# A change to a kernel

A Trainium2 kernel in Tile. Each change is traced through the code before it is run; then its result is given, and at the end why.

## The inputs

From the reference program:

~~~python
kernel_name = 'mk_gnn_preln_d1_gnn_r8_ca77dd'
_drawn_inputs = setup_inputs
def setup_inputs(seed: int=0):
    np.random.seed(seed)
    _w = jnp.asarray
    def _rec_inputs():
        import jax
        import jax.numpy as jnp
        _gk = jax.random.key(seed)
        x = -0.000202 + 1 * jax.random.normal(jax.random.fold_in(_gk, 1), (6250, 128), jnp.float32)
        src = jax.random.randint(jax.random.fold_in(_gk, 2), (200000,), 0, 6250, jnp.int32)
        dst = jnp.minimum((6250 * jax.random.uniform(jax.random.fold_in(_gk, 3), (200000,)) ** 2.0).astype(jnp.int32), 49999)
        _o = jnp.argsort(dst, stable=True)
        src = src[_o]
        dst = dst[_o]
        edge_attr_20 = jax.random.uniform(jax.random.fold_in(_gk, 11), (200000, 20), jnp.float32, 0.0, 1)
        edge_weight1 = jax.random.uniform(jax.random.fold_in(_gk, 13), (200000, 1), jnp.float32, 0.0, 1)
        return (x, src, dst, edge_attr_20, edge_weight1)
    x, src, dst, edge_attr_20, edge_weight1 = _rec_inputs()
    def _L0_gnn_setup():
        import jax, jax.numpy as jnp
        import numpy as np
        N_ATOMS = 6250
        N_PAIRS = 200000
        F = 128
        NF = 128
        RBF = 20
        LOG2 = float(np.log(2.0))
        def shifted_softplus(x):
            return jax.nn.softplus(x) - LOG2
        key = jax.random.key(seed)
        ks = jax.random.split(key, 12)
        inv = lambda n: 1.0 / np.sqrt(n)
        return {'atomic_embedding': jax.random.normal(ks[0], (N_ATOMS, F), jnp.float32), 'pair_indices': jax.random.randint(ks[1], (2, N_PAIRS), 0, N_ATOMS, jnp.int32), 'f_ij': jax.random.uniform(ks[2], (N_PAIRS, RBF), jnp.float32), 'f_ij_cutoff': jax.random.uniform(ks[3], (N_PAIRS, 1), jnp.float32), 'W_in': jax.random.normal(ks[4], (F, NF), jnp.float32) * inv(F), 'W_f1': jax.random.normal(ks[5], (RBF, NF), jnp.float32) * inv(RBF), 'b_f1': jnp.zeros((NF,), jnp.float32), 'W_f2': jax.random.normal(ks[6], (NF, NF), jnp.float32) * inv(NF), 'b_f2': jnp.zeros((NF,), jnp.float32), 'W_o1': jax.random.normal(ks[7], (NF, F), jnp.float32) * inv(NF), 'b_o1': jnp.zeros((F,), jnp.float32), 'W_o2': jax.random.normal(ks[8], (F, F), jnp.float32) * inv(F), 'b_o2': jnp.zeros((F,), jnp.float32)}
    _L0_gnn_all = _L0_gnn_setup()
    _L0_gnn_in = {k: v for k, v in _L0_gnn_all.items() if k in ('W_in', 'W_f1', 'b_f1', 'W_f2', 'b_f2', 'W_o1', 'b_o1', 'W_o2', 'b_o2')}
    del _L0_gnn_all
    return {'x': x, 'src': src, 'dst': dst, 'edge_attr_20': edge_attr_20, 'edge_weight1': edge_weight1, 'L0_gnn_W_in': _L0_gnn_in['W_in'], 'L0_gnn_W_f1': _L0_gnn_in['W_f1'], 'L0_gnn_b_f1': _L0_gnn_in['b_f1'], 'L0_gnn_W_f2': _L0_gnn_in['W_f2'], 'L0_gnn_b_f2': _L0_gnn_in['b_f2'], 'L0_gnn_W_o1': _L0_gnn_in['W_o1'], 'L0_gnn_b_o1': _L0_gnn_in['b_o1'], 'L0_gnn_W_o2': _L0_gnn_in['W_o2'], 'L0_gnn_b_o2': _L0_gnn_in['b_o2']}
def setup_inputs(seed=0):
    import zlib
    import numpy as np
    out = dict(_drawn_inputs(seed))
    spreads = {'L0_gnn_b_f1': (0.0, 0.1),
     'L0_gnn_b_f2': (0.0, 0.1),
     'L0_gnn_b_o1': (0.0, 0.1),
     'L0_gnn_b_o2': (0.0, 0.1)}
    factors = {}
    for name, (base, spread) in spreads.items():
        noise = np.random.default_rng([zlib.crc32(name.encode()), seed]).standard_normal(out[name].shape)
        drawn = base * np.exp(spread * noise) if base else spread * noise
        out[name] = jnp.asarray(drawn.astype(out[name].dtype))
    for name, factor in factors.items():
        out[name] = (out[name] * factor).astype(out[name].dtype)
    return out
~~~

## The kernel

This version passes the check below. Parts that the changes do not touch are left out, as marked.

~~~python
from contextlib import ExitStack
import concourse.bass as bass
import concourse.tile as tile
# ... lines 4 to 9 stand in the diff
F16 = mybir.dt.float16
AF = mybir.ActivationFunctionType
ALU = mybir.AluOpType
AX = mybir.AxisListType
PSUM = bass.MemoryType.PSUM
DRAM = bass.MemoryType.DRAM
SP = mybir.EngineType.SP
EPS = 1e-5
P = 128
SC = 1024
SEG = 512
GRP = 16
CAP = 32
OVC = 64
SLOTS = GRP * CAP + OVC
MP0 = 8
MPGAPS = (2, 2, 2, 3)
MPEND = 0
RND = 8
EXTRA = 0
RKQ = 8
UOFF = (2, 6)
SW = 16
LEARLY = 8
LLATE = 16
LCAP = 7
PW = 387
MW = 388
PREP_GAP = 9
TAIL_AHEAD = 5
WIN = 21
WSEG = 256
HB = 64
NR = 3 * WIN
NACC = 4
FPARTS = ((0, 3), (3, 2), (5, 1))
CQ = 16
EARLY_N = 256
ZMAX = 60.0
@with_exitstack
def tile_gnn(ctx: ExitStack, tc: tile.TileContext, x, fB, cT, srcT, srcr, dstr, win_, wf1, wf2, bias, bo1c, wo1,
             wo2, consts, ident, cmap, out, n_edges):
    nc = tc.nc
    N = out.shape[0]
    NP = x.shape[0]
    NB, RB, BE = fB.shape
    EP = NB * BE
    KF = 6 * RB
    K1 = KF + 3
    FE = RB * BE // P
    NSC = EP // SC
    HALF = NSC // 2
    spread = big(NSC)
    NCH = -(-n_edges // P)
    NQ = -(-NCH // 4)
    NPT = NP // P
    groups = node_groups(NP)
    tgroups = [(g * 512, min(4, (NP - g * 512) // P)) for g in range(-(-NP // 512))]
    NG = len(groups)
    caps = base_caps(NP, NSC)
    ACC_R = NP + P
    GN = NP // GRP
    ZR = 10 if ACC_R % 10 == 0 else 1
    ZL = 3
    K1_END, K2_END, K3_END = 2, 8, 140
    Z2, Z3 = [0,0,1,1,2,2,3,3,4,4], [5+2*j for j in range(10)]
    mpq = sorted_quads(NQ)
    mpi = {q: n for n, q in enumerate(mpq)}
    units = unit_its(mpq)
    splain = [q for q in range(NQ) if q not in mpi]
    plain = {q: n for n, q in enumerate(splain)}
    NS = len(splain)
    LB, LE = listed(NS) if spread else (0, 0)
    CE = min(128, EP // P) if spread else EP // P
    CB = min(4 * NS + 64, EP // P) if spread else 0
    lend = splain[LE - 1] if LE else 0
    scat = [0] * (NQ + 60)
    for q in splain:
        scat[q + (2 if LB <= plain[q] < LE else 4)] += min(4, NCH - 4 * q)
    NW = (LE - LB) // SW
# ... lines 90 to 97 left out
    cp = ctx.enter_context(tc.tile_pool(name="cp", bufs=1))
# ... lines 99 to 102 left out
    sp_ = edge.enter_context(tc.tile_pool(name="sp", bufs=4))
    ps = edge.enter_context(tc.tile_pool(name="ps", bufs=2, space=PSUM))
    accs = []
    for k in range(NACC):
        a_ = dp.tile([ACC_R + LR, P], F32, name=f"acc{k}")
        accs.append(a_)
# ... lines 109 to 129 left out
    wo1_sb = cp.tile([P, P], F32, name="wo1_sb")
# ... lines 131 to 143 left out
    for i in range(2):
        mo_ = cp.tile([P, 132], F32, name=f"mo{i}")
        mos.append(mo_)
# ... lines 147 to 166 left out
    def prep_stat(g):
# ... lines 168 to 175 left out
        nc.vector.tensor_scalar(var[:, :T], mv[:, :T, 1], EPS, None, op0=ALU.add)
# ... lines 177 to 183 left out
    def prep_norm(g):
# ... lines 185 to 189 left out
        nc.vector.tensor_scalar(rs[:, :T], rs[:, :T], -0.5, 1.5, op0=ALU.mult, op1=ALU.add)
        nc.vector.tensor_tensor(rs[:, :T], rs[:, :T], r0[:, :T], op=ALU.mult)
        xn = wk.tile([P, 2, P], F32, tag="rm", name="xn", bufs=1)
        for t in range(T):
            nc.vector.tensor_scalar(xn[:, t], x_sb[:, o // P + t], pst[g]["mv"][:, t, 0:1], rs[:, t:t + 1],
                                    op0=ALU.subtract, op1=ALU.mult)
# ... lines 196 to 213 left out
    def prep_x1(g):
        T = groups[g][1]
        x3 = wk.tile([P, 2, 3, P], BF16, tag="x3", name="x3", bufs=1)
        nc.scalar.copy(x3[:, :T, 0], pst[g]["xs"][:, :T])
        pst[g]["x3"] = x3
    def prep_rm(g):
        T = groups[g][1]
        rm = wk.tile([P, 2, P], F32, tag="rm", name="rm", bufs=1)
        nc.vector.tensor_tensor(rm[:, :T], pst[g]["xs"][:, :T], pst[g]["x3"][:, :T, 0], op=ALU.subtract)
        pst[g]["rm"] = rm
    def prep_x2(g):
        T = groups[g][1]
        nc.scalar.copy(pst[g]["x3"][:, :T, 1], pst[g]["rm"][:, :T])
    def prep_x3(g):
# ... lines 228 to 230 left out
        nc.vector.tensor_tensor(x3[:, :T, 2], pst[g]["rm"][:, :T], x3[:, :T, 1], op=ALU.subtract)
# ... lines 232 to 241 left out
    def fb_1(b):
        f3 = wk.tile([P, 3, FE], BF16, tag="f3", name="f3", bufs=2)
        nc.scalar.copy(f3[:, 0], fst[b]["f"])
        fst[b]["f3"] = f3
    def fb_2(b):
        nc.vector.tensor_reduce(fmax[:, b:b + 1], fst[b]["f"], axis=AX.X, op=ALU.max, apply_absolute_value=True)
        fr = wk.tile([P, FE], F32, tag="fr", name="fr", bufs=1)
        nc.vector.tensor_tensor(fr, fst[b]["f"], fst[b]["f3"][:, 0], op=ALU.subtract)
        fst[b]["fr"] = fr
    def fb_3(b):
        nc.scalar.copy(fst[b]["f3"][:, 1], fst[b]["fr"])
    def fb_4(b):
        f3 = fst[b]["f3"]
        nc.vector.tensor_tensor(f3[:, 2], fst[b]["fr"], f3[:, 1], op=ALU.subtract)
# ... lines 256 to 290 left out
    def s1_oh(q):
        if q % 2 == 0:
            rb = loads[q // 2][1]
            oh = wk.tile([P, 512], BF16, tag="oh", name="oh")
            v = slice(0, min(2, NQ - q) * HB)
            nc.vector.tensor_scalar(oh[v], rb[v], rowid[v], None, op0=ALU.is_equal)
            late["oh"] = oh
        st[q]["oh"] = late["oh"]
# ... lines 299 to 343 left out
    def l_scan(w):
        dup = lst["dup", w]
        j = sp_.tile([P, 4 * SW], F32, tag="lj", name="lj", bufs=1)
        nc.vector.tensor_tensor_scan(j, dup, dup, 0.0, op0=ALU.add, op1=ALU.max)
# ... lines 348 to 356 left out
    def l_index(w):
        n0 = 4 * (LB + SW * w)
        dup, j, pre = lst.pop(("dup", w)), lst.pop(("j", w)), lst.pop(("pre", w))[:, 0:1]
        row = sp_.tile([P, 4 * SW], F32, tag="lrow", name="lrow", bufs=1)
        nc.vector.tensor_scalar(row, j, pre, None, op0=ALU.add)
        oh = sp_.tile([P, P + LCAP + 1], BF16, tag="loh", name="loh", bufs=1)
        nc.vector.tensor_scalar(oh[:, :P + LCAP], iotl, pre, None, op0=ALU.is_equal)
        bad = sp_.tile([P, 4 * SW], F32, tag="lbad", name="lbad", bufs=1)
        nc.vector.tensor_scalar(bad, row, float(P), None, op0=ALU.is_gt)
        nc.vector.scalar_tensor_tensor(bad, j, float(LCAP), bad, op0=ALU.is_gt, op1=ALU.max)
        nc.vector.tensor_scalar(row, row, float(l_base(w) - 1), None, op0=ALU.add)
        nc.vector.scalar_tensor_tensor(j, row, trash, bad, op0=ALU.subtract, op1=ALU.mult)
        nc.vector.tensor_tensor(row, row, j, op=ALU.subtract)
        nc.vector.tensor_tensor(row, row, dup, op=ALU.mult)
# ... lines 371 to 373 left out
        lst["ji", w], lst["oh", w] = ji, oh
    def l_id(w):
# ... lines 376 to 382 left out
        two = sp_.tile([P, LCAP, 2], BF16, tag="ltwo", name="ltwo", bufs=1)
        nc.vector.tensor_copy(two[:, :, 0], own)
        nc.vector.tensor_tensor(two[:, :, 1], own, two[:, :, 0], op=ALU.subtract)
        lst["two", w] = two
    def l_place(w):
        t = ps.tile([P, 512], F32, tag="B", name="lid", bufs=4)
        oh, two = lst.pop(("oh", w)), lst.pop(("two", w))
        for k in range(LCAP):
            o = LCAP - 1 - k
            nc.tensor.matmul(t[:, 0:2], oh[:, o:o + P], two[:, k], start=(k == 0), stop=(k == LCAP - 1))
        lst["lid", w] = t
    def l_take(w):
        nc.vector.tensor_reduce(idl[:, w:w + 1], lst.pop(("lid", w))[:, 0:2], axis=AX.X, op=ALU.add)
# ... lines 396 to 417 left out
    def l_copy(j):
        s = sp_.tile([P, 132], F32, tag="os", name="os", bufs=4)
        nc.scalar.copy(s[:, :P + 1], mp["L", j].pop("sum")[:, :P + 1])
        mp["L", j]["os"] = s
    def l_ji(j):
        jd = sp_.tile([P, 2], F32, tag="ojd", name="ojd", bufs=3)
        nc.vector.tensor_scalar(jd[:, 0:1], idl[:, j:j + 1], trash, None, op0=ALU.subtract)
# ... lines 425 to 429 left out
    def s2_pe_x(q):
# ... lines 431 to 437 left out
        for c in range(4):
            nc.tensor.matmul(xg[:, c, :], st[q]["oh"][a:a + NR, c * P:(c + 1) * P], wn[a:a + NR, c // 2, :],
# ... lines 440 to 460 left out
    def s3_pe(q):
# ... lines 462 to 465 left out
        for h in range(2):
# ... lines 467 to 470 left out
            st[q]["p"].append(pp)
    def s3_copy(q, h):
# ... lines 473 to 476 left out
        nc.scalar.copy(st[q]["s"][:, 2 * h:2 * h + 2, :129], st[q]["p"][h][:, :, :129])
    def s3_idx(q):
# ... lines 479 to 483 left out
        if late.get("jg") != g:
# ... lines 485 to 487 left out
            nc.vector.tensor_scalar(late["jd"][:, :n16], srcT_sb[:, 16 * g:16 * g + n16], trash, None,
                                    op0=ALU.subtract)
# ... lines 490 to 510 left out
    def scatter(s, ji, rows=ACC_R):
        k = acc_of(sc_n[0])
        sc_n[0] += 1
        nc.gpsimd.indirect_dma_start(out=accs[k][:rows, :], out_offset=bass.IndirectOffsetOnAxis(ap=ji, axis=0), in_=s,
                                     in_offset=None, compute_op=ALU.add)
    rk = {}
    mp = {}
    def rank_group(r):
# ... lines 519 to 528 left out
        nc.vector.tensor_tensor(G[:, :nc4], ge[:, :nc4, :GRP], ge[:, :nc4, 1:], op=ALU.subtract)
        cnt = wk.tile([P, 4 * RKQ], F32, tag="cnt", name="cnt", bufs=1)
        nc.vector.tensor_reduce(cnt[:, :nc4], ge[:, :nc4, 1:GRP], axis=AX.X, op=ALU.add)
        loc = wk.tile([P, 4 * RKQ], F32, tag="loc", name="loc", bufs=1)
        nc.vector.scalar_tensor_tensor(loc[:, :nc4], cnt[:, :nc4], float(-GN), srcf, op0=ALU.mult, op1=ALU.add)
        ext = wk.tile([P, 4 * RKQ, 3], BF16, tag="ext", name="ext")
        nc.vector.memset(ext[:, :, 0], 0.0)
        nc.vector.tensor_scalar(ext[:, :nc4, 1], loc[:, :nc4], float(-(GN // 2)), None, op0=ALU.add)
# ... lines 537 to 550 left out
    def rank_own(r):
# ... lines 552 to 556 left out
        nc.vector.tensor_reduce(rank, pr, axis=AX.X, op=ALU.add)
# ... lines 558 to 564 left out
    def rank_slot(r):
# ... lines 566 to 569 left out
        nc.vector.scalar_tensor_tensor(a, rk[r]["cnt"], float(CAP), rk[r]["rank"], op0=ALU.mult, op1=ALU.add)
        t = wk.tile([P, 4 * RKQ], F32, tag="rt", name="rt", bufs=1)
        tn = t[:, :n]
        nc.vector.scalar_tensor_tensor(tn, po, float(GRP * CAP), a, op0=ALU.add, op1=ALU.subtract)
        nc.vector.tensor_tensor(tn, tn, ov, op=ALU.mult)
        nc.vector.tensor_tensor(a, a, tn, op=ALU.add)
        nc.vector.scalar_tensor_tensor(tn, po, float(OVC), ov, op0=ALU.is_ge, op1=ALU.mult)
        pos = wk.tile([P, 4 * RKQ], F32, tag="pos", name="pos")
        nc.vector.scalar_tensor_tensor(pos[:, :n], tn, 4096.0, a, op0=ALU.mult, op1=ALU.add)
# ... lines 579 to 590 left out
    def part_new(q):
        mp.setdefault(q, {})["pt"] = wk.tile([P, 4, PW], F32, tag="pt", name="pt")
        return mp[q]["pt"]
    def part_rem(q, k):
        pt = mp[q]["pt"]
        a = pt[:, :, (k - 1) * P:k * P]
        nc.vector.tensor_tensor(pt[:, :, k * P:(k + 1) * P], a, high(a), op=ALU.subtract)
        if k == 2:
            del st[q]
    def part_ext(q):
        r, j = divmod(mpi[q], RKQ)
        nc.scalar.copy(mp[q]["pt"][:, :, 3 * P:PW], rk[r]["ext"][:, 4 * j:4 * j + 4])
    def permute(q, s):
        t = ps.tile([P, 512], F32, tag="B", name="pq", bufs=4)
        for c in range(4):
            nc.tensor.matmul(t[:, :PW], mp[q]["pm"][:, c, s * P:(s + 1) * P], high(mp[q]["pt"][:, c:c + 1, :PW])[:, 0],
                             start=(c == 0), stop=(c == 3))
        mp[q]["q", s] = t
    def perm_out(q, s):
        mp[q]["ms", s] = wk.tile([P, MW], BF16, tag=f"ms{s}", name="mst", bufs=RND + max(EXTRA, 2 * s))
        nc.scalar.copy(mp[q]["ms", s][:, :PW], mp[q].pop(("q", s))[:, :PW])
    def over_pe(q):
# ... lines 613 to 615 left out
        for c in range(4):
            w = mp[q]["pm"][:, c, GRP * CAP:]
            pt = high(mp[q]["pt"][:, c:c + 1])[:, 0]
            nc.tensor.matmul(o[:, :P + 3], w, pt[:, 2 * P:PW], start=(c == 0), stop=False)
            nc.tensor.matmul(o[:, :P], w, pt[:, P:2 * P], start=False, stop=False)
            nc.tensor.matmul(o[:, :P], w, pt[:, :P], start=False, stop=(c == 3))
        mp[q]["po"] = t
    def over_out(q):
        h = mpi[q] % 2 * OVC
        mo = mos[mpi[q] // 2 % 2]
        nc.scalar.copy(mo[h:h + OVC, :P + 3], mp[q].pop("po")[h:h + OVC, :P + 3])
    def over_none(q):
        nc.vector.memset(mos[mpi[q] // 2 % 2][OVC:, :P + 3], 0.0)
    def over_idx(q):
        mo = mos[mpi[q] // 2 % 2]
        so = sp_.tile([P, 1], F32, tag="ovs", name="ovs", bufs=3)
        nc.vector.scalar_tensor_tensor(so, mo[:, P + 2:P + 3], float(GN), mo[:, P + 1:P + 2], op0=ALU.mult, op1=ALU.add)
# ... lines 633 to 646 left out
        nc.vector.tensor_scalar(eq, mp[q].pop("row")[:, :P], mp[q]["so"], None, op0=ALU.is_equal)
# ... lines 648 to 652 left out
    def over_copy(q):
        s = sp_.tile([P, 132], F32, tag="os", name="os", bufs=4)
        nc.scalar.copy(s[:, :P + 4], mp[q].pop("sum")[:, :P + 4])
# ... lines 656 to 665 left out
    def unit_oh(r, s, h):
        qs = round_quads(mpq, r)
        for q in qs[:len(qs) // 2] if h == 0 else qs[len(qs) // 2:]:
# ... lines 669 to 671 left out
            mp[q]["oh"] = so
    un = {}
    def unit_pe(r, s):
        ts = []
        for g in range(4):
            t = ps.tile([P, 512], F32, tag="B", name="un", bufs=4)
            ts.append(t)
        qs = round_quads(mpq, r)
        for q in qs:
            for k in range(3):
                for g in range(4):
                    v = slice(g * CAP, (g + 1) * CAP)
                    nc.tensor.matmul(ts[g][:, :GN], mp[q]["ms", s][v, k * P:(k + 1) * P], mp[q]["oh"][v],
                                     start=(q == qs[0] and k == 0), stop=(q == qs[-1] and k == 2))
        un[r, s] = ts
    def unit_evac(r, s):
        for g, t in enumerate(un.pop((r, s))):
# ... lines 689 to 692 left out
            else:
                nc.vector.tensor_tensor(v, t[:, :GN], v, op=ALU.add)
# ... lines 695 to 707 left out
    def load_idx(s, lo, hi, tag, **kw):
        dst_sb = wk.tile([HALF, hi - lo], I32, tag=tag, name="dst_sb", **kw)
        nc.sync.dma_start(dst_sb, dstr[s * HALF:(s + 1) * HALF, lo:hi])
        src_i = wk.tile([HALF, hi - lo], I32, tag=tag, name="src_i", **kw)
        nc.sync.dma_start(src_i, srcr[s * HALF:(s + 1) * HALF, lo:hi])
        idx[s, lo] = (dst_sb, src_i)
# ... lines 714 to 724 left out
    def src_cast(s, lo, hi, eng, tag, **kw):
        s16 = wk.tile([HALF, hi - lo], I16, tag=tag, name="s16", **kw)
        eng.tensor_copy(s16, idx[s, lo][1])
        nc.sync.dma_start(src16[s * HALF:(s + 1) * HALF, lo:hi], s16)
    with tc.manual_schedule():
# ... lines 730 to 734 left out
        for i in range(3):
            ft_ = cp.tile([P, SC], BF16, name=f"ft{i}")
            fts.append(ft_)
# ... lines 738 to 766 left out
        def split3(dst, src, rows, c0, tag):
# ... lines 768 to 770 left out
            nc.vector.tensor_tensor(r, src, p[:, 0], op=ALU.subtract)
            nc.vector.tensor_copy(p[:, 1], r)
            nc.vector.tensor_tensor(p[:, 2], r, p[:, 1], op=ALU.subtract)
            nc.vector.tensor_scalar(dst, p[:, 0], con[:rows, c0:c0 + 1], None, op0=ALU.mult)
            for k in range(1, 3):
                nc.vector.scalar_tensor_tensor(dst, p[:, k], con[:rows, c0 + k:c0 + k + 1], dst, op0=ALU.mult,
                                               op1=ALU.add)
        def rel(s, lo, hi, tag, **kw):
            dst_sb = idx[s, lo][0]
            k0, k1 = lo // WSEG, hi // WSEG
            b_ = base_i[:, s, k0:k1]
            nc.vector.tensor_scalar(b_, dst_sb[:, ::WSEG], con[:HALF, 5 + s:6 + s], 0.0, op0=ALU.min, op1=ALU.max)
            rel_f = wk.tile([HALF, hi - lo], F32, tag="f3", name="rel_f", bufs=2)
            nc.vector.tensor_tensor(
                rel_f.rearrange("p (h e) -> p h e", e=WSEG), dst_sb.rearrange("p (h e) -> p h e", e=WSEG),
                b_.unsqueeze(2).to_broadcast([HALF, k1 - k0, WSEG]), op=ALU.subtract)
            rel_b = wk.tile([HALF, hi - lo], BF16, tag=tag, name="rel_b", **kw)
            nc.vector.tensor_scalar(rel_b, rel_f, 255.0, None, op0=ALU.min)
            nc.sync.dma_start(reld[s * HALF:(s + 1) * HALF, lo:hi], rel_b)
# ... lines 790 to 803 left out
        rel0 = rel(0, 0, SC, "pt")
# ... lines 805 to 808 left out
        src_cast(0, 0, SC, nc.gpsimd, "pt")
# ... lines 810 to 821 left out
        for i in range(2):
            m_ = cp.tile([P, 4, 132], F32, name=f"m{i}")
            nc.vector.tensor_copy(m_[:, :, 128:129], wgt.unsqueeze(1).to_broadcast([P, 4, 1]))
            ms.append(m_)
# ... lines 826 to 829 left out
        nc.vector.tensor_scalar(iotl, iotw[:, GN // 2:GN // 2 + P + LCAP], float(LCAP - 1), None, op0=ALU.subtract)
# ... lines 831 to 836 left out
        def at(i, point, fn, *a):
            hooks.setdefault((i, point), []).append((fn, a))
# ... lines 839 to 849 left out
        def half_load(k):
            t_ = wk.tile([HALF, 2, SEG], I32, tag="pm", name="half")
            v = slice(k * SEG, (k + 1) * SEG)
# ... lines 853 to 855 left out
        def half_piece(k):
            lo, hi = k * SEG, (k + 1) * SEG
            r = rel(1, lo, hi, "x3", bufs=1)
            src_cast(1, lo, hi, nc.vector, "h", bufs=1)
# ... lines 860 to 896 left out
        def late_loads():
            nc.sync.dma_start(bo2b, bias[1:2, :].to_broadcast([P, P]))
            nc.sync.dma_start(bo1_sb, bo1c)
            nc.sync.dma_start(wo1_sb, wo1)
# ... lines 901 to 908 left out
        def late_add():
            nc.vector.tensor_tensor(bo2b, bo2b, late["bps"][:, 0], op=ALU.add)
# ... lines 911 to 943 left out
        def r0_add(g):
# ... lines 945 to 947 left out
            nc.vector.tensor_tensor(v, u, v, op=ALU.add)
        def x_bias(t):
            n = min(4, NPT - t)
            v = x_sb[:, t:t + n]
            nc.vector.tensor_tensor(v, v, bo2b.unsqueeze(1).to_broadcast([P, n, P]),
                                    op=ALU.add)
# ... lines 954 to 1132 left out
    flagi = cp.tile([1, 2], I32, name="flagi")
    nc.vector.tensor_scalar(flagi[:, 0:1], flag1, 0.0, float(NCH), op0=ALU.is_gt, op1=ALU.mult)
    nc.vector.tensor_copy(flagi[:, 1:2], zcol[0:1, 3:4])
    anew = nc.values_load(flagi[:, 1:2], min_val=0, max_val=1, skip_runtime_bounds_check_because="0 or 1")
    with tc.For_i(0, anew, 1):
        nc.vector.memset(accT, 0.0)
        for k in range(1, NACC):
            for j in range(ZR):
                zero_piece(nc.sync, k, j)
    trips = nc.values_load(flagi[:, 0:1], min_val=0, max_val=NCH,
                           skip_runtime_bounds_check_because="0 or the number of chunks")
    with tc.For_i(0, trips, 1) as ci:
        dcol = wk.tile([P, 1], I32, bufs=1, tag="dcol", name="dcol")
        nc.sync.dma_start(dcol, dstr.rearrange("s (e o) -> (s e) o", o=1)[bass.ds(ci * P, P), :])
        rcol = wk.tile([P, 1], BF16, bufs=1, tag="rcol", name="rcol")
        nc.sync.dma_start(rcol, reld.rearrange("s (e o) -> (s e) o", o=1)[bass.ds(ci * P, P), :])
        scol = wk.tile([P, 1], I32, bufs=1, tag="scol", name="scol")
        nc.sync.dma_start(scol, srcr.rearrange("s (e o) -> (s e) o", o=1)[bass.ds(ci * P, P), :])
        ccol = wk.tile([P, 1], F32, bufs=1, tag="ccol", name="ccol")
        nc.sync.dma_start(ccol, cT[:, bass.ds(ci, 1)])
        xcol = wk.tile([P, 1], BF16, bufs=1, tag="xcol", name="xcol")
        cm = wk.tile([1, 1], I32, bufs=1, tag="cm", name="cm")
        nc.sync.dma_start(cm, cmap[0:1, bass.ds(ci, 1)])
        _, (cr,) = nc.values_load_multi_w_load_instructions(
            cm, engines=[SP], min_val=0, max_val=EP // P - 1,
            skip_runtime_bounds_check_because="a column of the table")
        nc.sync.dma_start(xcol, dropd[:, bass.ds(cr, 1)])
        sb = wk.tile([P, P], I32, bufs=1, tag="oeq", name="fsb")
        nc.sync.dma_start(sb, srcr.rearrange("s e -> (s e)")[bass.ds(ci * P, P)].unsqueeze(0).to_broadcast([P, P]))
        ft = wk.tile([P, P], BF16, tag="oh", name="fft")
        nc.vector.memset(ft[96:P, :], 1.0)
        fsel = fsd.rearrange("b g (r e) -> b (g r) e", r=RB)
        for g, m in FPARTS:
            nc.sync.dma_start(ft[g * RB:(g + m) * RB, :], fsel[bass.ds(ci // (BE // P), 1), :m * RB,
                                                               bass.ds((ci % (BE // P)) * P, P)]
                              .rearrange("o m e -> (o m) e"))
        x3 = wk.tile([P, 3, P], BF16, tag="pt", name="fx3")
        nc.gpsimd.indirect_dma_start(out=x3.rearrange("p k f -> p (k f)"), out_offset=None,
                                     in_=tab.rearrange("(n k) f -> n (k f)", k=3),
                                     in_offset=bass.IndirectOffsetOnAxis(ap=dcol[:, 0:1], axis=0))
        ok = wk.tile([P, 4], F32, bufs=1, tag="ok", name="ok")
        nc.vector.tensor_scalar(ok[:, 0:1], rcol, float(WIN), None, op0=ALU.is_ge)
        nc.vector.tensor_scalar(ok[:, 1:2], rcol, 0.0, None, op0=ALU.is_lt)
        nc.vector.tensor_tensor(ok[:, 2:3], ok[:, 0:1], ok[:, 1:2], op=ALU.add)
        nc.vector.tensor_tensor(ok[:, 2:3], ok[:, 2:3], zcol[:, 3:4], op=ALU.max)
        nc.vector.scalar_tensor_tensor(ok[:, 3:4], ok[:, 2:3], xcol, ccol, op0=ALU.max, op1=ALU.mult)
        xw = wk.tile([P, P], F32, bufs=1, tag="rm", name="fxw")
        nc.vector.tensor_tensor(xw, x3[:, 0], x3[:, 1], op=ALU.add)
        nc.vector.tensor_tensor(xw, xw, x3[:, 2], op=ALU.add)
        z = ps.tile([P, P], F32, tag="A", name="fz", bufs=4)
        nc.tensor.matmul(z, ws, ft[:K1, :], start=True, stop=True)
        e = wk.tile([P, P], F32, tag="a", name="fe")
        nc.scalar.activation(e, z, AF.Abs)
        nc.scalar.activation(e, e, AF.Exp, scale=-1.0)
        nc.scalar.activation(e, e, AF.Ln, bias=half, scale=0.5)
        a = wk.tile([P, P], F32, tag="a", name="fa")
        nc.vector.scalar_tensor_tensor(a, z, 0.0, e, op0=ALU.max, op1=ALU.add)
        W = ps.tile([P, P], F32, tag="A", name="fW", bufs=4)
        nc.tensor.matmul(W, onesb[HB:], b2rep[HB:, 0, :], start=True, stop=False)
        nc.tensor.matmul(W, a, w2, start=False, stop=True)
        m = wk.tile([P, 132], F32, tag="xc", name="fm")
        nc.vector.tensor_copy(m[:, 128:129], wgt)
        nc.vector.scalar_tensor_tensor(m[:, :P], W, ok[:, 3:4], xw, op0=ALU.mult, op1=ALU.mult)
        eq = wk.tile([P, P], F32, tag="eq", name="feq", bufs=3)
        nc.vector.tensor_tensor(eq, sb, scol.to_broadcast([P, P]), op=ALU.is_equal)
        pp = ps.tile([P, 132], F32, tag="B", name="fpp", bufs=4)
        nc.tensor.matmul(pp[:, :129], eq, m[:, :129], start=True, stop=True)
        s = wk.tile([P, P], F32, bufs=1, tag="dg", name="fs")
        nc.scalar.copy(s, pp[:, :P])
        dlt = wk.tile([P, 2], F32, bufs=1, tag="dlt", name="dlt")
        nc.vector.tensor_scalar(dlt[:, 0:1], scol, trash, None, op0=ALU.subtract)
        nc.vector.scalar_tensor_tensor(dlt[:, 1:2], pp[:, 128:129], wgt2, dlt[:, 0:1], op0=ALU.is_lt, op1=ALU.mult)
        ji = wk.tile([P, 1], I32, bufs=1, tag="fji", name="fji")
        nc.vector.tensor_scalar(ji, dlt[:, 1:2], trash, None, op0=ALU.add)
        nc.gpsimd.indirect_dma_start(out=accs[1][:, :], out_offset=bass.IndirectOffsetOnAxis(ap=ji[:, 0:1], axis=0),
                                     in_=s, in_offset=None, compute_op=ALU.add)
    edge.close()
    la = ctx.enter_context(tc.tile_pool(name="la", bufs=TAIL_AHEAD + 2))
    tk = ctx.enter_context(tc.tile_pool(name="tk", bufs=3))
    pt = ctx.enter_context(tc.tile_pool(name="pt", bufs=2, space=PSUM))
# ... lines 1213 to 1218 stand in the diff
            nc.sync.dma_start(t_[:, :T], accs[k][o:o + T * P, :].rearrange("(t p) f -> p t f", p=P))
            tl.setdefault(g, {})[k] = t_
        def t_sum1(g):
            T = tgroups[g][1]
            a2 = tl[g][2]
            nc.gpsimd.tensor_tensor(a2[:, :T], a2[:, :T], tl[g][3][:, :T], op=ALU.add)
        def t_sum2(g):
            T = tgroups[g][1]
            a1 = tl[g][1]
            eng = nc.vector if g % 2 else nc.gpsimd
            eng.tensor_tensor(a1[:, :T], a1[:, :T], tl[g][2][:, :T], op=ALU.add)
        def t_tp(g):
            tp = pt.tile([P, 4, P], F32, tag="tp", name="tp")
            for t in range(tgroups[g][1]):
                nc.tensor.transpose(tp[:, t, :], tl[g][1][:, t, :], idt)
            tl[g]["tp"] = tp
        def t_cp(g):
            o, w = tgroups[g][0], tgroups[g][1] * P
            oT = tk.tile([P, 512], F32, tag="oT", name="oT")
            nc.vector.tensor_tensor(oT[:, :w], tl[g]["tp"].rearrange("p t f -> p (t f)")[:, :w], accT[:, o:o + w],
                                    op=ALU.add)
            tl[g]["oT"] = oT
# ... lines 1241 to 1247 stand in the diff
            z = tl[g]["z"]
            e = tk.tile([P, 512], F32, tag="e", name="te")
            nc.scalar.activation(e[:, :w], z[:, :w], AF.Abs, bias=bo1_sb)
            nc.scalar.activation(e[:, :w], e[:, :w], AF.Exp, scale=-1.0)
            l = tk.tile([P, 512], F32, tag="l", name="tl")
            nc.scalar.activation(l[:, :w], e[:, :w], AF.Ln, bias=half, scale=0.5)
            tl[g]["l"] = l
        def t_act(g):
            w = tgroups[g][1] * P
            a = tk.tile([P, 512], F32, tag="a", name="ta")
            nc.vector.scalar_tensor_tensor(a[:, :w], tl[g]["z"][:, :w], nbo1, tl[g]["l"][:, :w], op0=ALU.max,
                                           op1=ALU.add)
            tl[g]["act"] = a
        def t_y(g):
            y = pt.tile([P, 4, P], F32, tag="y", name="ty")
            for t in range(tgroups[g][1]):
                nc.tensor.matmul(y[:, t, :], tl[g]["act"][:, t * P:(t + 1) * P], wo2_sb, start=True, stop=True)
            tl[g]["y"] = y
        def t_out(g):
            o, T = tgroups[g]
            w = T * P
            y = tk.tile([P, 4, P], F32, tag="yo", name="yo")
            nc.vector.tensor_tensor(y[:, :T], tl[g]["y"][:, :T], x_sb[:, o // P:o // P + T, :], op=ALU.add)
            full = min(T, max(0, (N - o) // P))
            if full:
                nc.sync.dma_start(out[o:o + full * P, :].rearrange("(t p) f -> p t f", p=P), y[:, :full])
            rest = min(N - o, w) - full * P
            if rest > 0:
                nc.sync.dma_start(out[o + full * P:o + full * P + rest, :], y[:rest, full, :])
            del tl[g]
        for g in range(min(TAIL_AHEAD, TG)):
            for k in (1, 2, 3):
                t_load(g, k)
        for j in range(-1, TG + 4):
            if TAIL_AHEAD <= j + TAIL_AHEAD < TG:
                for k in (1, 2, 3):
                    t_load(j + TAIL_AHEAD, k)
            if j + 1 < TG:
                t_sum1(j + 1)
                t_sum2(j + 1)
            if 0 <= j < TG:
                t_tp(j)
            if 0 <= j - 1 < TG:
                t_cp(j - 1)
                t_z(j - 1)
            if 0 <= j - 3 < TG:
                t_act(j - 3)
                t_y(j - 3)
            if 0 <= j - 1 < TG:
                t_ln(j - 1)
            if 0 <= j - 4 < TG:
                t_out(j - 4)
def sorted_quads(nq):
    qs, q = [], MP0
    while q < nq - MPEND:
        qs.append(q)
        q += MPGAPS[(len(qs) - 1) % len(MPGAPS)]
    return qs if len(qs) % RND <= EXTRA else qs[:len(qs) // RND * RND]
def round_quads(qs, r):
    last = len(qs) // RND - 1
    return qs[r * RND:] if r == last else qs[r * RND:(r + 1) * RND]
def unit_slots(qs, r):
    if r == len(qs) // RND - 1:
        return [qs[-1] + 6 + 2 * s for s in range(4)]
    per, end = sum(MPGAPS), qs[RND * r + RND - 1] + 5
    return [i for i in range(end, end + 4 * per) if (i - MP0) % per in UOFF][:4]
def listed(ns):
    k = (ns - LEARLY - LLATE) // SW
    b = (ns - LLATE - SW * k) // 4 * 4
    return b, b + SW * k
def unit_its(qs):
    return {i for r in range(len(qs) // RND) for i in unit_slots(qs, r)}
def clear(i, busy, n=1):
    while any(i + k in busy for k in range(n)):
        i += 1
    return i
def node_groups(n):
    first = min(EARLY_N, n)
    return [(0, first // P)] + [(o, min(2, (n - o) // P)) for o in range(first, n, 256)]
def big(n_sc):
# ... lines 1328 to 1331 left out
def base_caps(n, n_sc):
    groups = node_groups(n)
    caps = []
    for s in range(n_sc):
# ... lines 1336 to 1341 left out
        caps.append(ready - WIN)
# ... lines 1343 to 1406 left out
def kernel(**inputs):
# ... lines 1408 to 1413 left out
    for name, a in _layout(inputs).items():
        a = np.ascontiguousarray(a)
        arrays[f"in_{name}_dram"] = a
        args.append(nc.dram_tensor(f"in_{name}_dram", a.shape, mybir.dt.from_np(a.dtype), kind="ExternalInput").ap())
    args.append(nc.dram_tensor("out_0_dram", (n_nodes, P), F32, kind="ExternalOutput").ap())
# ... lines 1419 to 1422 left out
~~~

## The check

Each version is built for the chip and then run in the instruction-level simulator with its race detector on. The run must end, and the outputs must be finite and agree with the reference within bounds. A version can fail by a data race, a semaphore race, a deadlock, NaN or inf, wrong values, a read of memory that it has not written, or a refusal by the build. The simulator fills memory that was never written with NaN and refuses most reads of bytes that still belong to an earlier tile. Tile gives a tile its slot at its first write; tiles of one tag take their slots in the order in which the code first writes them, while other ready work may be reordered; a deadlock over slots is found when the kernel is built.

## Change 1, to the kernel above

~~~diff
--- before.py
+++ after.py
@@ -4,6 +4,7 @@
 from concourse import mybir
 from concourse._compat import with_exitstack
 F32 = mybir.dt.float32
+F32R = mybir.dt.float32r
 BF16 = mybir.dt.bfloat16
 I32 = mybir.dt.int32
 I16 = mybir.dt.int16
@@ -1213,6 +1214,10 @@
     with tc.manual_schedule():
         tl = {}
         TG = len(tgroups)
+        w1h = tk.tile([P, P], F32R, name="w1h", bufs=1)
+        w1l = tk.tile([P, P], F32R, name="w1l", bufs=1)
+        nc.scalar.copy(w1h, wo1_sb)
+        nc.vector.tensor_tensor(w1l, wo1_sb, w1h, op=ALU.subtract)
         def t_load(g, k):
             o, T = tgroups[g]
             t_ = la.tile([P, 4, P], F32, tag=f"a{k}", name="ta_in")
@@ -1241,7 +1246,16 @@
         def t_z(g):
             w = tgroups[g][1] * P
             z = pt.tile([P, 512], F32, tag="z", name="tz", bufs=4)
-            nc.tensor.matmul(z[:, :w], wo1_sb, tl[g]["oT"][:, :w], start=True, stop=True)
+            hi = tk.tile([P, 512], F32R, name="oh", bufs=2)
+            lo = tk.tile([P, 512], F32R, name="ol", bufs=2)
+            nc.scalar.copy(hi[:, :w], tl[g]["oT"][:, :w])
+            nc.vector.tensor_tensor(lo[:, :w], tl[g]["oT"][:, :w], hi[:, :w], op=ALU.subtract)
+            for k in range(4):
+                v = slice(32 * k, 32 * k + 32)
+                nc.tensor.matmul(z[:, :w], w1l[v], lo[v, :w], start=(k == 0), stop=False)
+            nc.tensor.matmul(z[:, :w], w1l, hi[:, :w], start=False, stop=False)
+            nc.tensor.matmul(z[:, :w], w1h, lo[:, :w], start=False, stop=False)
+            nc.tensor.matmul(z[:, :w], w1h, hi[:, :w], start=False, stop=True)
             tl[g]["z"] = z
         def t_ln(g):
             w = tgroups[g][1] * P
~~~

### Trace

1. The hunks in order.
   - Hunk 1 adds the dtype alias `F32R`.
   - Hunk 2 adds two [128,128] F32R tiles in pool `tk`, `w1h` and `w1l`, each with bufs=1. One ScalarE copy fills `w1h` and one VectorE subtract fills `w1l`, both reading `wo1_sb`.
   - Hunk 3 replaces the single fp32 matmul of `t_z` into `z` (tag "z", 4 PSUM buffers). It adds F32R tiles `hi` and `lo` (names "oh" and "ol", bufs=2, [128,512]), a ScalarE copy, a VectorE subtract, four matmuls over 32-partition slices, and three matmuls over 128 partitions. All seven matmuls write `z[:, :w]`.

2. Does `wo1_sb` hold data when `nc.scalar.copy(w1h, wo1_sb)` runs? It is filled by `nc.sync.dma_start(wo1_sb, wo1)` in `late_loads`. The call site is left out, but the removed matmul read the same tile in the same tail section, and the new reads come at its start. The load is inside the edge phase that `edge.close()` ends before the new tiles are traced. `wo1_sb` belongs to `cp`, entered on `ctx`, so it outlives that close. Tile derives the wait from the DMA write to both readers.

3. Are `w1h` and `w1l` right in value? `w1h` is `wo1` stored as F32R. `w1l` reads `w1h` after that copy, by a RAW dependency from ScalarE to VectorE, and holds the residue. Both operands start at partition 0 in SBUF, so the two-quadrant hazard of VectorE does not arise. Each tile is written once and has its own slot, so no rotation can take it away.

4. Are `hi` and `lo` written before they are read? For g=0, j=1 calls `t_cp(0)`, which writes `oT[:, :w]`, then `t_z(0)`. The copy writes `hi[:, :w]`, the subtract writes `lo[:, :w]`, and the matmuls read only `[:w]`. The last group may have w below 512, and every access uses the same w. Columns past w are never read, so no NaN fill is reached.

5. Can the two slots of `hi` and `lo` close a cycle? All readers of group g's `hi` and `lo` are inside `t_z(g)`. Group 2 takes the slot of group 0, whose seven matmuls were queued two trips earlier and need only `w1l`, `w1h`, `hi`, `lo` and a free `z`. The `z` of group g is last read by `t_act(g)`, in trip g+3. Group g+4 asks for its slot in trip g+5. Four `z` buffers therefore suffice, as they did for the single matmul. `t_ln(g)` still follows `t_z(g)` on ScalarE, with the new copy ahead of it, and the copy waits on `t_cp` and, from group 2 on, on the readers of group g-2's `hi`, whose slot it takes. No loop of waits forms.

6. Space. The new tiles cost 2·512 bytes for the weights and 4·2048 bytes for `hi` and `lo`, 9 KiB per partition in total. The wk and sp pools of the edge phase appear to be released by `edge.close()`, but the cp sum is partly left out, so no total can be formed. PSUM is unchanged: "tp" two banks, "z" four, "y" two, eight in all.

7. Are the operands legal? The PE reads SBUF slices starting at partitions 0, 32, 64 and 96, the row positions that the Trainium skill's TensorE page allows. Passing code already takes such slices in `unit_pe`, `v = slice(g * CAP, (g + 1) * CAP)` with CAP=32. Both operands of each matmul are F32R, and each has its values produced by an instruction writing F32R. The output is fp32, at most 512 columns, one bank. The text does not show whether the builder has further F32R demands.

8. Do the flags accumulate the right sum? k=0 has start, which clears the bank's bits over all four quadrants, since M is 128 columns of `w1l`. k=1, 2, 3 add, then three more products add, and the last has stop. In program order the sum is w1l·lo + w1l·hi + w1h·lo + w1h·hi, which is the product wo1ᵀ·oT. So the arithmetic is right if the writes land one after another.

9. Do they land one after another? The lines are

   `v = slice(32 * k, 32 * k + 32)`
   `nc.tensor.matmul(z[:, :w], w1l[v], lo[v, :w], start=(k == 0), stop=False)`

   k=0 uses partitions 0–31, row tile (0,0). k=1 uses 32–63, row tile (32,0); k=2 uses 64–95; k=3 uses 96–127. Each output is partitions 0–127, columns 0 to 511, of one bank: the same four bank × quadrant pairs for all four. The TensorE page of the Trainium skill says matmuls in distinct row groups run concurrently, starting about 4 ns apart, whereas streaming 512 columns takes about 213 ns. So k=1 is writing the bank while k=0 is still writing it.

10. Does in-order completion rescue this? Matmuls start and end in program order, but two whose spans overlap still write during the same cycles. The PSUM page of the Trainium skill says different row tiles may not access one bank at the same time, that software must order them, and that two such writes into one bank × quadrant raise the collision, measured with error 1004 from 4 columns up. Here w is at least 128.

11. Does Tile add a wait between them? For two TensorE instructions in one bank it gives queue order only, which is enough except across row tiles. Giving each row tile its own PSUM tile would make it safe. There is no semaphore between k=0 and k=1, since both are on the PE and the dependency is carried by the queue. Nothing in `t_z` separates them: the loop body contains only the matmul.

12. How does the older code avoid this? `unit_pe` also cycles through four row tiles, but writes `ts[g][:, :GN]`, with a fresh `ps.tile` for each g. One bank belongs to one row tile. In the fallback, `onesb[HB:]` with K=64 is followed by `w2` over 128 rows, whose rows overlap the first's. The new loop is different: four disjoint row groups share a bank. The three later full-row matmuls overlap every row group, so the exposure is among k=0 to 3.

13. Finding, weighed. Operand origin, slots, flags and values close. The four row-tile matmuls of `t_z` write one PSUM bank with nothing but queue order between them, for every group, starting with g=0. This is a PSUM bank conflict met on every schedule, before any wrong value could be compared. Remaining doubt is whether the detector models row tiles, and whether the builder objects to something in the F32R operands. The forecast is a data race in the first `t_z`, between k=0 and k=1.

Verdict before the run: it fails with a data race (chance of passing: 20 in 100).

### Result

The version failed with a data race.

~~~text
PsumBankConflict: PSUM bank conflict (core 0): PE WRITE(tz_41669) and the earlier PE WRITE(tz_41669) both use PSUM bank 2, partitions 0-31, and nothing orders them: the earlier instruction is PE instruction #34381 and engine PE is only synchronized with PE instructions through #34376. PSUM collision: two Tensor Engine matmuls from different row tiles (stationary operands at SBUF partitions 0 and 32, tiling mode 32x128) write the same PSUM bank quadrant (partitions 0-127 and 0-127) without ordering. The PE array runs different row tiles of one tiling mode concurrently; on trn2 this is NRT error 1004 (PSUM_COLLISION) at 4 or more fp32 columns per matmul and silently wrong sums at 1-2 columns.
Prior Instruction I-41674 :  PE Matmult wait:S[DVE_49]>=4339 out=[dt.float32@tz_41669_set:[[512, 128], [1, 512]]] in=[dt.float32r@ol_41671_set:[[512, 32], [1, 512]], dt.float32r@w1l_41606_set:[[128, 32], [1, 128]]] start_tensor_calc=True stop_tensor_calc=False tile_size=(32, 128) tile_position=(0, 0) 
Current Instruction I-41675 :  PE Matmult out=[dt.float32@tz_41669_set:[[512, 128], [1, 512]]] in=[dt.float32r@ol_41671_set+16384:[[512, 32], [1, 512]], dt.float32r@w1l_41606_set+4096:[[128, 32], [1, 128]]] start_tensor_calc=False stop_tensor_calc=False tile_size=(32, 128) tile_position=(32, 0) 
~~~

## Trying a fix

Steps 9 to 11 found this fault: I-41674 and I-41675 are `k=0` and `k=1` of the loop over `w1l[v]`, stationary operands at SBUF partitions 0 and 32, both writing all 512 columns of `tz_41669` in bank 2. One full-row matmul supplies the missing order; separate PSUM tiles would exceed eight banks.

~~~diff
--- before.py
+++ after.py
@@ -1251,7 +1251,5 @@
             nc.scalar.copy(hi[:, :w], tl[g]["oT"][:, :w])
             nc.vector.tensor_tensor(lo[:, :w], tl[g]["oT"][:, :w], hi[:, :w], op=ALU.subtract)
-            for k in range(4):
-                v = slice(32 * k, 32 * k + 32)
-                nc.tensor.matmul(z[:, :w], w1l[v], lo[v, :w], start=(k == 0), stop=False)
+            nc.tensor.matmul(z[:, :w], w1l, lo[:, :w], start=True, stop=False)
             nc.tensor.matmul(z[:, :w], w1l, hi[:, :w], start=False, stop=False)
             nc.tensor.matmul(z[:, :w], w1h, lo[:, :w], start=False, stop=False)
~~~

All four matmuls of `t_z` then use one row tile over 128 partitions, so queue order suffices for `z`. The contraction over 128 rows equals the four slices of 32 summed, and all four products of the split remain. The start flag stays on the first matmul, and no tile or byte is added. The remaining risk is a second fault in the tail, or F32R rounding that exceeds the bounds; the build has already accepted these operands. Chance of passing: 92 in 100.

The patched version passed the check.

The run confirms that without the row slices the check finds no conflict and the outputs stay within bounds; the patched version was not run on a chip. It cures the fault and gives up the four-way row split. The fix's "would exceed eight banks" holds only for added banks: tag "z" already has four, enough for four tiles at `g == 0`, though not for the next group while the tiles of `g == 0` are still unread.

## Why change 1 failed

The deciding rule is printed in the message and stated on the Trainium skill's PSUM page: different row tiles may not access one PSUM bank at the same time, and software must order them. Before the change, one matmul over all 128 rows of `wo1_sb` wrote `z`, so there was no second row tile.

A chip would be harmed too: the page gives error 1004 for such writes at 4 or more fp32 columns.

The trace in hindsight. Step 9 decided it, with steps 10 and 11 ruling out completion order and queue order as protection. The recounts hold: 2·512 plus 4·2048 bytes is 9 KiB, and tags "tp", "z" and "y" take 2 + 4 + 2 = 8 banks. Group g+4 takes its `z` in trip g+5, after `t_act(g)` in trip g+3.

Step 2 rested on the left-out call of `late_loads`, and step 6 on left-out `cp` tiles. The result settles that the checker models row tiles and that the build accepted the F32R operands, the two doubts of step 13. The patched version keeps `w1h`, `w1l`, `hi` and `lo`, so neither their space nor their source fails there.

To carry over. When a matmul is split by contraction rows into 32-partition slices that accumulate into one PSUM tile, check whether the slices are distinct row tiles writing one bank. Start and stop flags and queue order do not separate them. Give each row tile its own PSUM tile, order the writes by more than the queue, or use one matmul over all the rows, as the patch does.
